# A change to a kernel

A Trainium2 kernel in raw Bass. Each change is traced through the code before it is run; then its result is given, and at the end why.

## The inputs

From the reference program:

~~~python
kernel_name = 'mk_decoder_preln_d1_seqx_r2_f2cef7'
~~~

The reference program's inputs, by name, type and shape:

~~~text
x: float32 [8, 224, 512]
ctx_1024: float32 [8, 750, 512]
mask_1x1xSxS2_fk0: float32 [1, 1, 224, 750]
L0_attn_qkv_w: float32 [1536, 512]
L0_attn_proj_w: float32 [512, 512]
L0_attn_proj_b: float32 [512]
L0_attn_curvature: float32 [1, 4, 1, 1]
L0_xattn_Wq: float32 [512, 512]
L0_xattn_bq: float32 [512]
L0_xattn_Wk: float32 [512, 512]
L0_xattn_bk: float32 [512]
L0_xattn_Wv: float32 [512, 512]
L0_xattn_bv: float32 [512]
L0_xattn_Wo: float32 [512, 512]
L0_xattn_bo: float32 [512]
L0_ffn_w_q: float32 [512, 2048]
L0_ffn_bn_gamma: float32 [2048]
L0_ffn_bn_beta: float32 [2048]
L0_ffn_keys: float32 [8, 128, 2, 128]
L0_ffn_down_embed: float32 [16384, 512]
L0_ffn_up_embed: float32 [16384, 512]
~~~

## The kernel

This version passes the check below. Parts that the changes do not touch are left out, as marked.

~~~python
from contextlib import ExitStack
import concourse.bass as bass
from concourse import mybir
F32 = mybir.dt.float32
U32 = mybir.dt.uint32
ALU = mybir.AluOpType
ACT = mybir.ActivationFunctionType
AX_X = mybir.AxisListType.X
B, S, D = 8, 224, 512
SC = 750
H, HD = 16, 32
N_SDPA, N_HYP, N_COS = 6, 4, 6
N_DOT = N_SDPA + N_COS
HEADS = (*range(N_SDPA), *range(N_SDPA + N_HYP, H), *range(N_SDPA, N_SDPA + N_HYP))
P = 128
KC = D // P
TT = 112
NT = S // TT
CT, NC = 125, SC // 125
HC = SC // 2
HB = 3 * TT
NU = NT * H
HYW = TT + S
LN_EPS = 1e-5
NEG = -3.0e38
SQRT_HD = float(HD) ** 0.5
def spread(ap, axis, n):
    ap = ap.unsqueeze(axis)
    shape = list(ap.shape)
    shape[axis] = n
    return ap.to_broadcast(shape)
class Steps:
    def __init__(self, sem, per):
        self.sem, self.per = sem, per
    def at(self, b, n):
        return b * self.per + n
def self_units():
    return ([(t, h) for t in range(NT) for h in range(N_DOT)]
            + [(t, h) for t in range(NT) for h in range(N_DOT, H)])
UNITS = self_units()
N_SDOT = NT * N_DOT
# ... lines 42 to 44 left out
def build_attention(nc, a, x2_dram):
    with ExitStack() as ctx:
        def sb(name, shape, dt=F32):
            return ctx.enter_context(nc.sbuf_tensor(name, shape, dt))
        def psum(name, shape):
            return ctx.enter_context(nc.psum_tensor(name, shape, F32))
        def sem(name):
            return ctx.enter_context(nc.semaphore(name))
        def steps(name, per):
            return Steps(sem(name), per)
# ... lines 55 to 65 left out
        rot_cos = sb("rot_cos", [TT, NT, HD])
        rot_sin = sb("rot_sin", [TT, NT, HD])
        curv = sb("curv", [P, N_HYP])
# ... lines 69 to 73 left out
        neg_curv = sb("neg_curv", [P, N_HYP])
        inv_curv = sb("inv_curv", [P, N_HYP])
        root_inv_curv = sb("root_inv_curv", [P, N_HYP])
        norm_add = sb("norm_add", [TT, N_COS + N_HYP])
        factor = sb("factor", [TT, 2 * NT, H])
# ... lines 79 to 84 left out
        act_t = sb("act_t", [P, KC, S])
        stats = sb("stats", [TT, NT, 6])
        mean_var = sb("mean_var", [TT, NT, 2])
        var_eps = sb("var_eps", [TT, NT])
        rstd = sb("rstd", [TT, NT])
        qk = sb("qk", [TT, 2 * NT, D + P])
        sums = sb("sums", [TT, 2 * NT, N_COS + N_HYP])
# ... lines 92 to 98 stand in the diff
        prob = ring[:, 3:6, :]
        room = prob.rearrange("p i n -> p (i n)")
        rot_a = room[:, 0:2 * D].rearrange("p (i n) -> p i n", i=2)
        rot_b = room[:, 2 * D:4 * D].rearrange("p (i n) -> p i n", i=2)
        squares = neg_s[:, 0:2, 0:(N_COS + N_HYP) * HD]
        arg = neg_s[:, :, S:S + N_HYP * TT]
        hyp = qk[:, 0:3, 0:N_HYP * TT]
# ... lines 106 to 111 left out
        inv_spread = keys_t[:].rearrange("p c s -> p (c s)")[:, 0:NT * KC * TT].rearrange("p (t n) -> p t n", t=NT)
        ps_s = [psum(f"ps_s{i}", [P, 2, 512]) for i in range(2)]
        bank = [ps_s[0][:, 0, :], ps_s[0][:, 1, :], ps_s[1][:, 0, :], ps_s[1][:, 1, :]]
        ps_t = [psum(f"ps_t{i}", [P, 512]) for i in range(2)]
        ps_o = [psum(f"ps_o{i}", [P, 512]) for i in range(2)]
        def hyp_part(blocks, t, hh):
            return blocks[:, t:2 * t + 1, hh * TT:(hh + 1) * TT]
# ... lines 119 to 150 left out
        hyp_done = steps("hyp_done", N_HYP * NT)
        arg_ready = steps("arg_ready", N_HYP * NT)
# ... lines 153 to 158 left out
        s_done = steps("s_done", N_SDOT)
# ... lines 160 to 183 left out
        def head_rows_of(h):
            return slice(HD * (h % 4), HD * (h % 4 + 1))
# ... lines 186 to 194 left out
        def _(sp):
            def weight(dst, src, loaded):
                sp.dma_start(dst[:], src.rearrange("(c p) n -> p c n", p=P)).then_inc(loaded, 16)
# ... lines 198 to 210 left out
        def _(pe):
            def k_group(b, g, n):
                c, part = g // 2, g % 2
                for kc in range(KC):
                    mm = nc.tensor.matmul(bank[n % 4][:, 0:HC], w_k[:, kc, c * P:(c + 1) * P],
                                          ctx_t[:, kc, part * HC:(part + 1) * HC],
                                          start=(kc == 0), stop=(kc == KC - 1))
                mm.then_inc(k_done.sem, 1)
            def act_transpose(b, t):
                for c in range(KC):
                    mm = nc.tensor.transpose(ps_t[t][:, c * TT:(c + 1) * TT], x_n[:, t, c * P:(c + 1) * P],
                                             ident[0:TT, 0:TT])
                mm.then_inc(act_tr.sem, 1)
            def spread_sums(b, k):
                pe.wait_ge(inv_ready.sem, inv_ready.at(b, k + 1))
                for t in range(NT):
                    for c in range(KC):
                        mm = nc.tensor.matmul(ps_t[t][:, c * TT:(c + 1) * TT], head_rows[:, t * KC + c, :], inv_sum[:],
                                              start=True, stop=True)
                    mm.then_inc(inv_spread_done.sem, 1)
            def project(out, w, t, done):
                for kc in range(KC):
                    mm = nc.tensor.matmul(out[0:TT, :], act_t[:, kc, t * TT:(t + 1) * TT], w[:, kc, :],
                                          start=(kc == 0), stop=(kc == KC - 1))
                mm.then_inc(done.sem, 1)
            def v_step(b, m):
                j, kc = m // KC, m % KC
                if kc == 0:
                    if j < 2:
                        pe.wait_ge(arg_ready.sem, arg_ready.at(b, N_HYP * NT))
                    else:
                        pe.wait_ge(v_ready.sem, v_ready.at(b, j - 1))
                mm = nc.tensor.matmul(bank[2 + j % 2][0:CT, :], ctx_t[:, kc, j * CT:(j + 1) * CT], w_v[:, kc, :],
                                      start=(kc == 0), stop=(kc == KC - 1))
                if kc == KC - 1:
                    mm.then_inc(v_done.sem, 1)
            pe.wait_ge(w_k_in, 16)
            pe.wait_ge(pool_consts, 3)
            with pe.Fori(0, B) as b:
# ... lines 250 to 256 left out
                for j in range(3 * NT):
                    t, part = j // 3, j % 3
                    if part == 0:
# ... lines 260 to 264 left out
                    for kc in range(KC):
                        mm = nc.tensor.matmul(bank[j % 4][0:TT, :], act_t[:, kc, t * TT:(t + 1) * TT],
                                              w_qkv[:, kc, part * D:(part + 1) * D],
                                              start=(kc == 0), stop=(kc == KC - 1))
                    mm.then_inc(qkv_done.sem, 1)
                for g, last in zip(range(4, 7), ((vs_ready, 1), (rot_parts, 3), (rot_parts, 4))):
                    pe.wait_ge(last[0].sem, last[0].at(b, last[1]))
                    k_group(b, g, g + 2)
                for g in range(3 * NT):
# ... lines 274 to 284 left out
                    for c in range(KC if r < 2 else 2):
                        src = qk[:, 2 * t + r, c * P:(c + 1) * P] if r < 2 else qk[:, 2 * t + c, D:D + P]
                        mm = nc.tensor.transpose(ps_t[g % 2][:, c * TT:(c + 1) * TT], src, ident[0:TT, 0:TT])
                    mm.then_inc(qk_tr.sem, 1)
                pe.wait_ge(q_turned.sem, q_turned.at(b, 2 * NT))
                pe.wait_ge(k_turned.sem, k_turned.at(b, NT))
                pe.wait_ge(k_ready.sem, k_ready.at(b, 2 * KC))
                for g in range(N_HYP * NT):
                    t, hh = g // N_HYP, g % N_HYP
# ... lines 294 to 303 stand in the diff
                    nk = (t + 1) * TT
                    if u < 2:
# ... lines 306 to 314 stand in the diff
                    if u >= 2:
                        pe.wait_ge(pt_ready.sem, pt_ready.at(b, u - 1))
                    for j in range(t + 1):
                        mm = nc.tensor.transpose(ps_t[u % 2][0:TT, j * TT:(j + 1) * TT],
                                                 prob[:, u % 3, j * TT:(j + 1) * TT], ident[0:TT, 0:TT])
                    mm.then_inc(p_tr.sem, 1)
                def weigh(u):
                    t, h = UNITS[u]
                    pe.wait_ge(pt_ready.sem, pt_ready.at(b, u + 1))
                    for j in range(t + 1):
                        mm = nc.tensor.matmul(out_t(t, h), v_s[:, j, h * HD:(h + 1) * HD],
                                              prob_t[0:TT, u % 2, j * TT:(j + 1) * TT], start=(j == 0), stop=(j == t))
                    mm.then_inc(pv_done.sem, 1)
# ... lines 328 to 339 left out
                nc.tensor.transpose(ps_t[0][0:NU, 0:TT], row_sum[:], ident[0:TT, 0:TT]).then_inc(sum_tr.sem, 1)
# ... lines 341 to 343 left out
                for t in range(NT):
                    pe.wait_ge(act_ready.sem, act_ready.at(b, NT + t + 1))
                    project(ps_o[t], w_proj, t, proj_done)
# ... lines 347 to 353 left out
                for c in range(KC):
                    for kc in range(KC):
                        mm = nc.tensor.matmul(bank[c][:, 0:S], w_q[:, kc, c * P:(c + 1) * P], act_t[:, kc, :],
                                              start=(kc == 0), stop=(kc == KC - 1))
                    mm.then_inc(q2_done.sem, 1)
                def cross_scores(p):
                    if p >= 1:
                        pe.wait_ge(cs_masked.sem, cs_masked.at(b, 2 * p))
                    for part in range(2):
                        for u in (2 * p, 2 * p + 1):
                            t, h = u // H, u % H
                            rows = head_rows_of(h)
                            mm = nc.tensor.matmul(ps_s[u % 2][0:TT, part, 0:HC], q_t[rows, h // 4, t * TT:(t + 1) * TT],
                                                  k_t[rows, h // 4, part * HC:(part + 1) * HC], start=True, stop=True)
                            if part == 1:
                                mm.then_inc(cs_done.sem, 1)
                def cross_turn(u):
                    pe.wait_ge(cp_ready.sem, cp_ready.at(b, u + 1))
                    for i in range(2):
                        if u >= 1:
                            pe.wait_ge(cpt_ready.sem, cpt_ready.at(b, 2 * u - 1 + i))
                        for j in range(3):
                            o = (3 * i + j) * CT
                            mm = nc.tensor.transpose(ps_t[i][0:CT, j * TT:(j + 1) * TT], ring[:, u % 6, o:o + CT],
                                                     ident[0:TT, 0:TT])
                        mm.then_inc(cp_tr.sem, 1)
                def cross_weigh(p):
                    for j in range(NC):
                        if j % 3 == 0:
                            pe.wait_ge(cpt_ready.sem, cpt_ready.at(b, 4 * p + 2 + j // 3 + 1))
                        for u in (2 * p, 2 * p + 1):
                            t, h = u // H, u % H
                            mm = nc.tensor.matmul(out_t(t, h), v_c[:, j, h * HD:(h + 1) * HD],
                                                  prob_t[0:CT, u % 2, j * TT:(j + 1) * TT], start=(j == 0),
                                                  stop=(j == NC - 1))
                    mm.then_inc(cpv_done.sem, 1)
# ... lines 390 to 399 left out
                nc.tensor.transpose(ps_t[0][0:NU, 0:TT], row_sum[:], ident[0:TT, 0:TT]).then_inc(sum_tr.sem, 1)
# ... lines 401 to 405 left out
        def _(dve):
# ... lines 407 to 414 left out
            nc.vector.drain()
# ... lines 416 to 418 left out
            nc.vector.drain().then_inc(consts, 1)
            def norm(b, src, k):
                for t in range(NT):
                    nc.vector.bn_stats(stats[:, t, :], src[:, t, :])
                nc.vector.drain()
                for t in range(NT):
                    nc.vector.bn_aggr(mean_var[:, t, :], stats[:, t, :])
                nc.vector.drain()
# ... lines 427 to 429 left out
                for t in range(NT):
                    nc.vector.tensor_scalar(x_n[:, t, :], src[:, t, :], mean_var[:, t, 0:1], rstd[:, t:t + 1],
                                            ALU.subtract, ALU.mult).then_inc(xn_ready.sem, 1)
# ... lines 433 to 441 left out
            def inverses(b, k):
                dve.wait_ge(sum_tr.sem, sum_tr.at(b, k + 1))
                nc.vector.reciprocal(inv_sum[:], ps_t[0][0:NU, 0:TT]).then_inc(inv_ready.sem, 1)
            def outputs(b, k):
# ... lines 446 to 448 left out
                nc.vector.drain()
# ... lines 450 to 454 left out
            with dve.Fori(0, B) as b:
# ... lines 456 to 459 left out
                for r in range(2 * NT):
                    t, part = r // 2, r % 2
# ... lines 462 to 470 left out
                    for s in range(2):
                        last = nc.vector.tensor_tensor(parts[:, :, s, :], src[:, :, 1 - s, :],
                                                       spread(rot_sin[:, t, s * HD // 2:(s + 1) * HD // 2], 1, H),
                                                       ALU.mult)
                    last.then_inc(rot_parts.sem, 1)
                for r in range(2 * NT):
                    dve.wait_ge(sq_ready.sem, sq_ready.at(b, r + 1))
                    nc.vector.tensor_reduce(sums[:, r, :], squares[:, r % 2, :].rearrange("p (h d) -> p h d", d=HD),
                                            AX_X, ALU.add).then_inc(sq_used.sem, 1)
                nc.vector.drain()
# ... lines 481 to 487 left out
                nc.vector.drain()
                nc.vector.reciprocal(factor[:, :, N_SDPA:N_DOT], sums[:, :, 0:N_COS])
                nc.vector.drain()
                nc.vector.tensor_scalar(factor[:, 0:2 * NT:2, N_SDPA:N_DOT], factor[:, 0:2 * NT:2, N_SDPA:N_DOT],
                                        SQRT_HD, None, ALU.mult)
                nc.vector.drain()
# ... lines 494 to 502 left out
                for g in range(N_HYP * NT):
                    t, hh = g // N_HYP, g % N_HYP
                    nk = (t + 1) * TT
# ... lines 506 to 509 left out
                def shift(u):
                    t, h = UNITS[u]
                    nk, off = (t + 1) * TT, t * TT
                    if u < N_SDOT:
                        dve.wait_ge(s_done.sem, s_done.at(b, u + 1))
# ... lines 515 to 520 left out
                    nc.vector.tensor_tensor_reduce(by_tile(neg_s[:, u % 3, 0:nk]), src,
                                                   by_tile(causal[:, off:off + nk]), -1.0, 3.4e38,
                                                   ALU.add, ALU.min, neg_max[:, u:u + 1]).then_inc(s_shifted.sem, 1)
                def turned(u):
                    t, h = UNITS[u]
                    nk = (t + 1) * TT
# ... lines 527 to 531 left out
                for u in range(NU + 3):
# ... lines 533 to 536 left out
                    if RECIP_AT <= u < RECIP_AT + 6:
# ... lines 538 to 540 left out
                        part = hyp[:, i // 2, (i % 2) * 2 * TT:(i % 2 + 1) * 2 * TT]
                        nc.vector.reciprocal(part, part)
                        if i % 2 == 1:
                            nc.vector.drain()
# ... lines 545 to 557 left out
                for t in range(NT):
                    dve.wait_ge(proj_done.sem, proj_done.at(b, t + 1))
                    nc.vector.tensor_tensor(x1[:, t, :], ps_o[t][0:TT, :], x_b[:, t, :], ALU.add)\
                        .then_inc(x1_ready.sem, 1)
                nc.vector.drain()
# ... lines 563 to 567 left out
                for c in range(1, KC, 2):
                    dve.wait_ge(q2_done.sem, q2_done.at(b, c + 1))
                    nc.vector.tensor_scalar(q_t[:, c, :], bank[c][:, 0:S], bq[:, c:c + 1], None, ALU.add)\
                        .then_inc(q2_ready[1].sem, 1)
                def masked(u):
                    t = u // H
# ... lines 574 to 576 left out
                    nc.vector.scalar_tensor_tensor(ring[:, u % 6, :].rearrange("p (i n) -> p i n", i=2),
                                                   ps_s[u % 2][0:TT, :, 0:HC], 1.0 / SQRT_HD,
                                                   mask[:, t, :].rearrange("p (i n) -> p i n", i=2),
                                                   ALU.mult, ALU.mult).then_inc(cs_masked.sem, 1)
                def shifted(u):
                    t = u // H
                    dve.wait_ge(cs_masked.sem, cs_masked.at(b, u + 1))
                    dve.sem_inc(passed_dve, 1)
                    nc.vector.tensor_tensor_reduce(ring[:, u % 6, :], ring[:, u % 6, :], mask_bias[:, t, :], -1.0, 3.4e38,
                                                   ALU.add, ALU.min, neg_max[:, u:u + 1]).then_inc(cs_shifted.sem, 1)
# ... lines 587 to 593 left out
                for t in range(NT):
                    dve.wait_ge(proj_done.sem, proj_done.at(b, NT + t + 1))
                    nc.vector.tensor_tensor(x2[:, t, :], ps_o[t][0:TT, :], x_b[:, t, :], ALU.add)\
                        .then_inc(x2_ready.sem, 1)
        @block.scalar
        def _(act):
            for dst, src in ((mask, a["mask"].rearrange("(t p) s -> p t s", p=TT)),
# ... lines 601 to 605 left out
                act.dma_start(dst[:], src).then_inc(tables_in, 16)
# ... lines 607 to 609 left out
            def k_out(b, g, n):
                act.wait_ge(k_done.sem, k_done.at(b, g + 1))
                c, part = g // 2, g % 2
                nc.scalar.activation(k_t[:, c, part * HC:(part + 1) * HC], bank[n % 4][:, 0:HC], ACT.Identity,
                                     bias=bk[:, c:c + 1]).then_inc(k_ready.sem, 1)
            nc.scalar.drain().then_inc(consts, 1)
            with act.Fori(0, B) as b:
                for g in range(4):
                    k_out(b, g, g)
                for t in range(NT):
                    j = 3 * t + 2
                    act.wait_ge(qkv_done.sem, qkv_done.at(b, j + 1))
                    nc.scalar.copy(v_s[:, t, :], bank[j % 4][0:TT, :]).then_inc(vs_ready.sem, 1)
# ... lines 623 to 625 left out
                for g in range(5, 7):
                    k_out(b, g, g + 2)
                for g in range(3 * NT):
                    t, r = g // 3, g % 3
                    if r == 1:
                        continue
                    if g == 3:
# ... lines 633 to 642 stand in the diff
                    t, h = UNITS[u]
                    nk = (t + 1) * TT
                    if u == ROOT_AT:
                        act.wait_ge(hyp_sq_ready.sem, hyp_sq_ready.at(b, 1))
                        nc.scalar.activation(hyp, hyp, ACT.Sqrt).then_inc(hyp_root_ready.sem, 1)
                    if u == LN_AT:
                        act.wait_ge(hyp_sum_ready.sem, hyp_sum_ready.at(b, 1))
# ... lines 650 to 653 left out
                    nc.scalar.activation(prob[:, u % 3, 0:nk], neg_s[:, u % 3, 0:nk], ACT.Exp,
                                         bias=neg_max[:, u:u + 1], scale=-1.0,
                                         accum_out=row_sum[:, t * H + h:t * H + h + 1]).then_inc(p_ready.sem, 1)
                for c in range(0, KC, 2):
                    act.wait_ge(q2_done.sem, q2_done.at(b, c + 1))
                    nc.scalar.activation(q_t[:, c, :], bank[c][:, 0:S], ACT.Identity, bias=bq[:, c:c + 1])\
# ... lines 660 to 664 left out
                def cross_turned(u):
                    for i in range(2):
# ... lines 667 to 669 left out
                        nc.scalar.copy(prob_t[0:CT, u % 2, i * HB:(i + 1) * HB], ps_t[i][0:CT, 0:HB])\
                            .then_inc(cpt_ready.sem, 1)
                for u in range(NU):
                    cross_exp(u)
                    if u >= 1:
                        cross_turned(u - 1)
                cross_turned(NU - 1)
                act.wait_ge(x2_ready.sem, x2_ready.at(b, NT))
                act.dma_start(batch_of(x2_v, b), x2[:]).then_inc(x2_stored.sem, 16)
# ... lines 679 to 684 stand in the diff
            pool.wait_ge(pool_consts, 1)
            nc.gpsimd.affine_select(out=ident[:], in_=ident[:], compare_op=ALU.not_equal, fill=1.0, base=0,
                                    pattern=[[-1, P]], channel_multiplier=1).then_inc(pool_consts, 1)
            nc.gpsimd.affine_select(out=head_rows[:].rearrange("r k (g d) -> r k g d", d=HD),
                                    in_=head_rows[:].rearrange("r k (g d) -> r k g d", d=HD),
                                    compare_op=ALU.not_equal, fill=1.0, base=0,
                                    pattern=[[-4, NT * KC], [-1, 4], [0, HD]], channel_multiplier=1)
            nc.gpsimd.affine_select(out=causal[:, 0:TT], in_=causal[:, 0:TT], compare_op=ALU.is_ge, fill=NEG, base=0,
                                    pattern=[[-1, TT]], channel_multiplier=1)
            nc.gpsimd.affine_select(out=causal[:, TT:], in_=causal[:, TT:], compare_op=ALU.is_ge, fill=NEG, base=TT,
                                    pattern=[[-1, S]], channel_multiplier=1).then_inc(pool_consts, 1)
            pool.wait_ge(consts, 2)
            with pool.Fori(0, B) as b:
                def root(k):
                    pool.wait_ge(var_ready.sem, var_ready.at(b, k + 1))
                    nc.gpsimd.tensor_tensor(rstd[:], var_eps[:], minus_half[:], ALU.pow).then_inc(rstd_ready.sem, 1)
                root(0)
                nc.gpsimd.tensor_tensor(x_b[:], x_in[:], spread(proj_b[0:TT, :], 1, NT), ALU.add)\
                    .then_inc(xb_ready.sem, 1)
                for r in range(2 * NT):
                    pool.wait_ge(rot_parts.sem, rot_parts.at(b, r + 1))
                    nc.gpsimd.tensor_tensor(qk[:, r, 0:D], rot_a[:, r % 2, :], rot_b[:, r % 2, :], ALU.add)\
# ... lines 707 to 710 left out
                    heads = qk[:, r, N_SDPA * HD:D]
                    nc.gpsimd.tensor_tensor(squares[:, r % 2, :], heads, heads, ALU.mult).then_inc(sq_ready.sem, 1)
                pool.wait_ge(arg_ready.sem, arg_ready.at(b, N_HYP * NT))
                pool.sem_inc(passed_pool, 1)
                nc.gpsimd.tensor_scalar(hyp, arg, 1.0, None, ALU.add).then_inc(arg1_ready.sem, 1)
                pool.wait_ge(hyp_root_ready.sem, hyp_root_ready.at(b, 1))
                nc.gpsimd.tensor_tensor(hyp, hyp, arg, ALU.add).then_inc(hyp_sum_ready.sem, 1)
                pool.wait_ge(hyp_ln_ready.sem, hyp_ln_ready.at(b, 1))
                pool.sem_inc(passed_pool, 1)
                for hh in range(N_HYP):
                    part = hyp[:, :, hh * TT:(hh + 1) * TT]
                    last = nc.gpsimd.tensor_scalar(part, part, root_inv_curv[0:TT, hh:hh + 1], 1e-6, ALU.mult, ALU.add)
                last.then_inc(hyp_scaled.sem, 1)
                root(1)
                nc.gpsimd.tensor_tensor(x_b[:], x1[:], spread(bo[0:TT, :], 1, NT), ALU.add)\
                    .then_inc(x1b_ready.sem, 1)
HF = 8
KD = 128
NK = 128
TOP = 8
NF = 2 * HF
TOK = B * S
NTF = TOK // P
QC = 4
QN = TOK // QC
# ... lines 736 to 742 stand in the diff
BN_EPS = 1e-5
PICK = NTF * TOP
def build_norm(nc, x2_dram, acc, xn_all, xn_t, ident):
    with ExitStack() as ctx:
        def sb(name, shape, dt=F32):
            return ctx.enter_context(nc.sbuf_tensor("n_" + name, shape, dt))
        def sem(name):
            return ctx.enter_context(nc.semaphore("n_" + name))
# ... lines 751 to 756 left out
        ps_t = [ctx.enter_context(nc.psum_tensor(f"n_ps_t{i}", [P, 512], F32)) for i in range(2)]
# ... lines 758 to 768 left out
        def _(sp):
            for i in range(2):
                n = slice(0, 2) if i == 0 else slice(2, NTF)
# ... lines 772 to 775 left out
        def _(pool):
# ... lines 777 to 779 left out
            with pool.Fori(0, NTF // 2) as i:
# ... lines 781 to 787 left out
        def _(pe):
            pe.sem_inc(turned, 2)
            with pe.Fori(0, NTF // 2) as i:
                for s in range(2):
                    pe.wait_ge(normed, 2 * i + s + 1)
                    pe.wait_ge(turned_out, 2 * i + s + 1)
                    for c in range(KC):
                        mm = nc.tensor.transpose(ps_t[s][:, c * P:(c + 1) * P], xn[:, s, c * P:(c + 1) * P], ident[:])
                    mm.then_inc(turned, 1)
        @block.vector
        def _(dve):
            def tile(n, s, view):
                nc.vector.bn_stats(stats[:], view)
                nc.vector.drain()
                nc.vector.bn_aggr(mean_var[:], stats[:])
                nc.vector.drain()
                nc.vector.tensor_scalar(var_eps[:], mean_var[:, 1:2], LN_EPS, None, ALU.add).then_inc(var_ready, 1)
# ... lines 805 to 807 left out
                nc.vector.tensor_scalar(xn[:, s, :], view, mean_var[:, 0:1], rstd[:], ALU.subtract, ALU.mult)\
# ... lines 809 to 813 left out
            with dve.Fori(1, NTF // 2) as i:
# ... lines 815 to 817 left out
        def _(act):
            act.sem_inc(turned_out, 2)
            with act.Fori(0, NTF // 2) as i:
                for s in range(2):
                    act.wait_ge(turned, 2 * i + s + 1 + 2)
                    nc.scalar.copy(xn_t[:, :, bass.ds((2 * i + s) * P, P)],
                                   ps_t[s][:].rearrange("p (c n) -> p c n", c=KC)).then_inc(turned_out, 1)
def build_experts(nc, a, out, acc, xn_all, xn_t, ident):
    with ExitStack() as ctx:
        def sb(name, shape, dt=F32):
            return ctx.enter_context(nc.sbuf_tensor("e_" + name, shape, dt))
        def psum(name, shape):
            return ctx.enter_context(nc.psum_tensor("e_" + name, shape, F32))
        def sem(name):
            return ctx.enter_context(nc.semaphore("e_" + name))
        rows = sb("rows", [P, RING, HU, 2 * D])
        w_q = sb("w_q", [P, 2, KC, KD])
        keys = sb("keys", [P, 2, NK])
        gamma = sb("gamma", [P, NF])
        beta = sb("beta", [P, NF])
        stats = sb("stats", [P, QC, 6])
# ... lines 839 to 844 left out
        q_t = sb("q_t", [P, TOK])
        best = sb("best", [P, 2, NTF, TOP])
        best_at = sb("best_at", [P, 2, NTF, TOP], U32)
        best_at_f = sb("best_at_f", [P, 2, NTF, TOP])
        pair = q_t[:, 0:NTF * TOP * TOP].rearrange("p (t x y) -> p t x y", x=TOP, y=TOP)
        match = q_t[:].rearrange("p (t k j) -> p t k j", k=TOP, j=TOP)
        top = sb("top", [P, NTF, TOP])
        at = sb("at", [P, NTF, TOP], U32)
        at_xy = sb("at_xy", [P, 2, PICK], U32)
        at_f = sb("at_f", [P, 2, PICK])
        chosen = sb("chosen", [P, 2, PICK])
        eight = sb("eight", [P, TOP])
        soft = sb("soft", [P, NTF, TOP])
        soft_sum = sb("soft_sum", [P, NTF])
        idx_next = sb("idx_next", [P, PICK], U32)
        gate_next = sb("gate_next", [P, PICK])
        idx = sb("idx", [P, PICK], U32)
        gate = sb("gate", [P, PICK])
        hidden = sb("hidden", [P, 2, HU])
        active = sb("active", [P, 2, HU])
        weight = sb("weight", [P, 2, HU])
        diag = sb("diag", [P, TOP, P])
        ps_q = [psum(f"ps_q{i}", [P, 512]) for i in range(QC)]
# ... lines 868 to 879 left out
        soft_in = sem("soft_in")
        soft_out = sem("soft_out")
        idx_ready = sem("idx_ready")
# ... lines 883 to 891 left out
        passed_dve = sem("passed_dve")
        passed_pool = sem("passed_pool")
        def nth(head, half):
            return 2 * head + half
        def uses(slot):
            return (NV - 1 - slot) // RING + 1
        def first(head):
# ... lines 899 to 934 stand in the diff
        def _(sp):
            sp.dma_start(gamma[:], a["gamma"]).then_inc(small_in, 16)
            sp.dma_start(beta[:], a["beta"]).then_inc(small_in, 16)
            w_v = a["ffn_wq"].rearrange("(c p) (f n) -> f p c n", p=P, n=KD)
            k_v = a["keys_t"].rearrange("p (f n) -> f p n", n=NK)
            def block_in(head, half):
                f = head + half * HF
# ... lines 942 to 947 left out
            for h in range(HF - 1):
# ... lines 949 to 951 left out
            for t in range(NTF):
                sp.wait_ge(acc_done, NTF * (HF - 1) + t + 1 + 2)
                sp.dma_start(out.rearrange("b s d -> (b s) d")[t * P:(t + 1) * P, :], acc[:, t, :])\
                    .then_inc(out_stored, 16)
            sp.wait_ge(out_stored, 16 * NTF)
        @block.gpsimd
        def _(pool):
            nc.gpsimd.iota(eight[:], [[1, TOP]], channel_multiplier=0, allow_small_or_imprecise_dtypes=True)\
                .then_inc(iota_ready, 1)
            table = a["experts"]
            for h in range(HF):
                pool.wait_ge(idx_ready, h + 1)
                pool.sem_inc(passed_pool, 1)
                for v in range(NV):
                    if v % (NV // 2) == 0:
                        part = slice(v // (NV // 2) * PICK // 2, (v // (NV // 2) + 1) * PICK // 2)
                        nc.gpsimd.tensor_copy(idx[:, part], idx_next[:, part]).then_inc(idx_here, 1)
                        pool.wait_ge(idx_here, 2 * h + v // (NV // 2) + 1)
                    last = v - RING if v >= RING else v + (NV - 1 - v) // RING * RING - NV
                    pool.wait_ge(rows_used, NV * h + last + 1 + RING)
                    pool.sem_inc(passed_pool, 1)
                    for k in range(HU):
                        e = v * HU + k
                        pool.indirect_dma_start(rows[:, v % RING, k, :], None, table[:, :],
# ... lines 976 to 978 left out
        def _(pe):
            def project(head, half, c):
# ... lines 981 to 983 left out
                if not (first(head) and half == 0):
                    pe.wait_ge(q_ready, QC * (n - 1) + c + 1)
                for kc in range(KC):
                    mm = nc.tensor.matmul(ps_q[c][:, 0:QN], w_q[:, half, kc, :], xn_t[:, kc, c * QN:(c + 1) * QN],
                                          start=(kc == 0), stop=(kc == KC - 1))
                mm.then_inc(q_done, 1)
            def match_keys(head, half, g):
                n = nth(head, half)
                pe.wait_ge(q_ready, QC * n + min(g + 2, QC))
                if not (first(head) and half == 0 and g < 2):
                    pe.wait_ge(searched, NG * n + g - 1)
                for i in group(g):
                    mm = nc.tensor.matmul(ps_m[g % 2][:, (i % TPB) * NK:(i % TPB + 1) * NK],
                                          q_t[:, i * P:(i + 1) * P], keys[:, half, :], start=True, stop=True)
                mm.then_inc(sims_made, 1)
            def steps(head, k):
                for stage, half, part in PE_STEPS.get(k, ()):
# ... lines 1001 to 1008 stand in the diff
                    mm = nc.tensor.matmul(ps_out[t % 2][:], diag[:, HU * (v % ND) + k, :], rows[:, v % RING, k, D:],
                                          start=(s == 0 and k == 0), stop=(s == SPT - 1 and k == HU - 1))
                mm.then_inc(rows_used, 1)
            pe.sem_inc(rows_used, RING)
            run_heads(steps, unit, lambda: None)
        @block.vector
        def _(dve):
            def count(head, half, c):
                dve.wait_ge(q_done, QC * nth(head, half) + c + 1)
                nc.vector.bn_stats(stats[:, c, :], ps_q[c][:, 0:QN])
                if c == QC - 1:
                    nc.vector.drain()
                    nc.vector.bn_aggr(mean_var[:], stats[:].rearrange("p c n -> p (c n)"))
                    nc.vector.drain()
                    nc.vector.tensor_scalar(var_eps[:], mean_var[:, 1:2], BN_EPS, None, ALU.add).then_inc(bn_var, 1)
            def affine(head, half):
                f = head + half * HF
                dve.wait_ge(bn_std, nth(head, half) + 1)
                nc.vector.reciprocal(rstd[:], std[:])
                nc.vector.drain()
                nc.vector.tensor_tensor(scale[:], rstd[:], gamma[:, bass.ds(f, 1)], ALU.mult)
                nc.vector.drain()
                nc.vector.tensor_tensor(shift[:], mean_var[:, 0:1], scale[:], ALU.mult)
                nc.vector.drain()
                nc.vector.tensor_tensor(shift[:], beta[:, bass.ds(f, 1)], shift[:], ALU.subtract)\
                    .then_inc(affine_ready, 1)
            def search(head, half, g):
                dve.wait_ge(sims_made, NG * nth(head, half) + g + 1)
                dve.sem_inc(passed_dve, 1)
                def sims(i):
                    return ps_m[g % 2][:, (i % TPB) * NK:(i % TPB + 1) * NK]
                for i in group(g):
                    nc.vector.max(best[:, half, i, :], sims(i))
                nc.vector.drain()
# ... lines 1043 to 1086 stand in the diff
                        count(head, half, part)
                    elif stage == "affine":
                        affine(head, half)
# ... lines 1090 to 1098 stand in the diff
                dve.wait_ge(rows_used, NV * h + SPT * (t + 1) + RING)
                nc.vector.tensor_tensor(acc[:, t, :], acc[:, t, :], ps_out[t % 2][:], ALU.add).then_inc(acc_done, 1)
            def unit(h, t, s, step):
                v = SPT * t + s
                b = v % 2
                dve.wait_ge(rows_in[v % RING], 16 * HU * (uses(v % RING) * h + v // RING + 1))
                for k in range(HU):
                    down = rows[:, v % RING, k, 0:D]
                    last = nc.vector.tensor_tensor_reduce(down, down, xn_all[:, t, :], 1.0, 0.0, ALU.mult, ALU.add,
                                                          hidden[:, b, k:k + 1])
                last.then_inc(hidden_ready, 1)
                if v == 0:
# ... lines 1111 to 1120 stand in the diff
            dve.sem_inc(acc_done, 2)
            dve.wait_ge(small_in, 32)
            dve.wait_ge(iota_ready, 1)
            run_heads(steps, unit, lambda: add_rows(HF - 1, NTF - 1))
        @block.scalar
        def _(act):
            def root(head, half):
                act.wait_ge(bn_var, nth(head, half) + 1)
                nc.scalar.activation(std[:], var_eps[:], ACT.Sqrt).then_inc(bn_std, 1)
            def affine(head, half):
# ... lines 1131 to 1134 left out
                for c in range(QC):
                    nc.scalar.activation(q_t[:, c * QN:(c + 1) * QN], ps_q[c][:, 0:QN], ACT.Identity,
                                         bias=shift[:], scale=scale[:]).then_inc(q_ready, 1)
            def soften(head):
                act.wait_ge(soft_in, head + 1)
                nc.scalar.activation(soft[:], soft[:], ACT.Exp).then_inc(soft_out, 1)
            def steps(head, k):
                for stage, half, part in ACT_STEPS.get(k, ()):
                    if stage == "root":
                        root(head, half)
                    elif stage == "affine":
                        affine(head, half)
                    else:
                        soften(head)
            def unit(h, t, s, step):
                v = SPT * t + s
                b = v % 2
                act.wait_ge(hidden_ready, NV * h + v + 1)
                nc.scalar.activation(active[:, b, :], hidden[:, b, :], ACT.Gelu_apprx_tanh).then_inc(active_ready, 1)
                act.wait_ge(weight_ready, NV * h + v + 1)
                act.wait_ge(rows_used, NV * h + v - ND + 1 + RING)
# ... lines 1156 to 1163 stand in the diff
    build_attention(nc, a, x2_dram)
    with ExitStack() as ctx:
        def sb(name, shape):
            return ctx.enter_context(nc.sbuf_tensor(name, shape, F32))
        acc = sb("acc", [P, NTF, D])
        xn_all = sb("xn_all", [P, NTF, D])
        xn_t = sb("xn_t", [P, KC, TOK])
# ... lines 1171 to 1182 left out
def kernel(**inputs):
# ... lines 1184 to 1187 left out
    rows = np.concatenate([np.arange(h * HD, (h + 1) * HD) for h in HEADS])
    qkv = inputs["L0_attn_qkv_w"].reshape(3, D, D)[:, rows, :].reshape(3 * D, D)
    half = HD // 2
    freqs = np.outer(np.arange(S, dtype=np.float32),
                     1.0 / 10000.0 ** (np.arange(0, HD, 2, dtype=np.float32) / HD)).astype(np.float32)
    cos, sin = np.cos(freqs).astype(np.float32), np.sin(freqs).astype(np.float32)
    arrays = {
        "x": inputs["x"],
        "ctx_t": inputs["ctx_1024"].transpose(0, 2, 1),
        "mask": inputs["mask_1x1xSxS2_fk0"].reshape(S, SC),
        "w_qkv_t": qkv.T,
        "w_proj_t": inputs["L0_attn_proj_w"][:, rows].T,
        "proj_b": inputs["L0_attn_proj_b"],
        "curv": np.broadcast_to(inputs["L0_attn_curvature"].reshape(1, N_HYP), (P, N_HYP)),
# ... lines 1202 to 1209 left out
        "keys_t": inputs["L0_ffn_keys"].transpose(3, 2, 0, 1).reshape(KD, NF * NK),
# ... lines 1211 to 1215 left out
    out = nc.dram_tensor("out_0", (B, S, D), mb.dt.float32, kind="ExternalOutput").ap()
    build(nc, aps, out)
    return run(nc, [{"in_" + k: v for k, v in arrays.items()}], core_ids=[0]).results[0]["out_0"]
~~~

## The check

Each version is built for the chip and then run in the instruction-level simulator with its race detector on. The run must end, and the outputs must be finite and agree with the reference within bounds. A version can fail by a data race, a semaphore race, a deadlock, NaN or inf, wrong values, a read of memory that it has not written, or a refusal by the build. The simulator fills memory that was never written with NaN and refuses most reads of bytes that still belong to an earlier tile. The race detector takes semaphore waits and drains, with what follows from them, as order. Queue order serves between TensorE's matmuls and transposes, except in the row-tile case below; on another engine it does not order a compute instruction's write after an earlier compute instruction's read, whatever the distance. It also counts as data races, when nothing orders them, two engines on one PSUM bank and 32-partition quadrant, reads included; two matmuls from different row tiles of one tiling mode into one bank and quadrant; and two Pool instructions in which different Q7 cores both read or both write the same 16 partitions, the cores being counted from each operand's start partition. A wait on an engine's compute instruction covers its earlier compute instructions. Most reads of SBUF or PSUM bytes last written under another tensor's name are refused, padding included.

## Change 1, to the kernel above

~~~diff
--- before.py
+++ after.py
@@ -92,7 +92,8 @@
         norms = sb("norms", [TT, 2 * NT, N_COS + N_HYP])
         v_s = sb("v_s", [TT, NT, D])
         keys_t = sb("keys_t", [P, KC + 1, S])
-        q_t = sb("q_t", [P, KC + 1, S])
+        q_m = sb("q_m", [P, H + N_HYP, S])
+        q_t = sb("q_t", [P, KC, S])
         ring = sb("ring", [TT, 6, SC])
         neg_s = ring[:, 0:3, :]
         neg_max = sb("neg_max", [TT, NU])
@@ -294,10 +295,9 @@
                     nk = (t + 1) * TT
                     if g >= N_HYP:
                         pe.wait_ge(arg_ready.sem, arg_ready.at(b, g - N_HYP + 1))
-                    rows = head_rows_of(hh)
                     for c in (KC - 1, KC):
-                        mm = nc.tensor.matmul(bank[hh][0:TT, 0:nk], q_t[rows, c, t * TT:(t + 1) * TT],
-                                              keys_t[rows, c, 0:nk], start=(c == KC - 1), stop=(c == KC))
+                        mm = nc.tensor.matmul(bank[hh][0:TT, 0:nk], q_m[:, 4 * c + hh, t * TT:(t + 1) * TT],
+                                              keys_t[:, c, 0:nk], start=(c == KC - 1), stop=(c == KC))
                     mm.then_inc(hyp_done.sem, 1)
                 def scores(u):
                     t, h = UNITS[u]
@@ -306,9 +306,8 @@
                         pe.wait_ge(arg_ready.sem, arg_ready.at(b, N_HYP + u + 1))
                     else:
                         pe.wait_ge(s_shifted.sem, s_shifted.at(b, u - 1))
-                    rows = head_rows_of(h)
-                    nc.tensor.matmul(bank[u % 2][0:TT, 0:nk], q_t[rows, h // 4, t * TT:(t + 1) * TT],
-                                     keys_t[rows, h // 4, 0:nk], start=True, stop=True).then_inc(s_done.sem, 1)
+                    nc.tensor.matmul(bank[u % 2][0:TT, 0:nk], q_m[:, h, t * TT:(t + 1) * TT],
+                                     keys_t[:, h // 4, 0:nk], start=True, stop=True).then_inc(s_done.sem, 1)
                 def turn(u):
                     t, h = UNITS[u]
                     pe.wait_ge(p_ready.sem, p_ready.at(b, u + 1))
@@ -633,10 +632,12 @@
                         k_out(b, 7, 9)
                     act.wait_ge(qk_tr.sem, qk_tr.at(b, g + 1))
                     cols = slice(t * TT, (t + 1) * TT)
-                    if r == 0:
-                        last = nc.scalar.copy(q_t[:, 0:KC, cols], ps_t[g % 2][:, 0:KC * TT].rearrange("p (c n) -> p c n", n=TT))
-                    else:
-                        nc.scalar.copy(q_t[:, KC, cols], ps_t[g % 2][:, 0:TT])
+                    for i in range(4):
+                        rows = slice(HD * i, HD * (i + 1))
+                        dst = q_m[rows, i:H:4, cols] if r == 0 else q_m[rows, H + i:H + i + 1, cols]
+                        n = KC if r == 0 else 1
+                        last = nc.scalar.copy(dst, ps_t[g % 2][rows, 0:n * TT].rearrange("p (c n) -> p c n", n=TT))
+                    if r == 2:
                         last = nc.scalar.copy(keys_t[:, KC, cols], ps_t[g % 2][:, TT:2 * TT])
                     last.then_inc(q_turned.sem, 1)
                 for u in range(NU):
@@ -679,6 +680,7 @@
             act.wait_ge(x2_stored.sem, 16 * (B + 1))
         @block.gpsimd
         def _(pool):
+            nc.gpsimd.memset(q_m[:], 0.0)
             nc.gpsimd.memset(ident[:], 0.0)
             nc.gpsimd.memset(head_rows[:], 0.0)
             nc.gpsimd.memset(causal[:], 0.0).then_inc(pool_consts, 1)
@@ -736,7 +738,7 @@
 TPB = 4
 NG = -(-NTF // TPB)
 RING = 6
-HU = 4
+HU = TOP // 2
 SPT = TOP // HU
 NV = NTF * SPT
 ND = TOP // HU
@@ -899,36 +901,43 @@
             return head == 0
         def group(g):
             return range(g * TPB, min(NTF, (g + 1) * TPB))
-        PE_STEPS = {**{c: [("project", 0, c)] for c in range(QC)},
-                    **{6 + c: [("project", 1, c), ("match", 0, c)] for c in range(QC)},
-                    12: [("match", 1, 0), ("match", 1, 1)], 14: [("match", 1, 2), ("match", 1, 3)]}
-        DVE_STEPS = {1: [("count", 0, 0)], 2: [("count", 0, 1)], 3: [("count", 0, 2)], 4: [("count", 0, 3)],
-                     5: [("affine", 0, 0)],
-                     7: [("search", 0, 0), ("count", 1, 0)], 8: [("search", 0, 1), ("count", 1, 1)],
-                     9: [("search", 0, 2), ("count", 1, 2)], 10: [("search", 0, 3), ("count", 1, 3)],
-                     11: [("affine", 1, 0)],
-                     13: [("search", 1, 0), ("search", 1, 1)],
-                     15: [("search", 1, 2), ("search", 1, 3), ("pairs", 0, 0)], 16: [("choice", 0, 0)]}
-        ACT_STEPS = {4: [("root", 0, 0)], 5: [("affine", 0, 0)], 10: [("root", 1, 0)], 11: [("affine", 1, 0)],
-                     15: [("soften", 0, 0)]}
-        N_STEPS = 17
-        LEAD = 6
+        PE_STEPS = {0: [("project", 0, 0)], 2: [("project", 0, 1)], 4: [("project", 0, 2)], 6: [("project", 0, 3)],
+                    10: [("project", 1, 0)], 12: [("project", 1, 1)], 14: [("project", 1, 2)], 16: [("project", 1, 3)],
+                    11: [("match", 0, 0)], 13: [("match", 0, 1)], 15: [("match", 0, 2)], 17: [("match", 0, 3)],
+                    22: [("match", 1, 0)], 23: [("match", 1, 1)], 25: [("match", 1, 2)], 27: [("match", 1, 3)]}
+        DVE_STEPS = {2: [("count", 0, 0)], 4: [("count", 0, 1)], 6: [("count", 0, 2)], 8: [("count", 0, 3)],
+                     10: [("affine", 0, 0)],
+                     12: [("count", 1, 0)], 14: [("count", 1, 1)], 16: [("count", 1, 2)], 18: [("count", 1, 3)],
+                     13: [("search", 0, 0)], 15: [("search", 0, 1)], 17: [("search", 0, 2)], 19: [("search", 0, 3)],
+                     20: [("affine", 1, 0)],
+                     24: [("search", 1, 0)], 25: [("search", 1, 1)], 27: [("search", 1, 2)], 29: [("search", 1, 3)],
+                     30: [("pairs", 0, 0)], 31: [("pairs", 0, 1)], 32: [("pairs", 0, 2)],
+                     33: [("choice", 0, 0)], 34: [("choice", 0, 1)], 35: [("choice", 0, 2)], 36: [("choice", 0, 3)],
+                     37: [("choice", 0, 4)]}
+        ACT_STEPS = {8: [("root", 0, 0)], 10: [("affine", 0, 0)], 18: [("root", 1, 0)], 20: [("affine", 1, 0)],
+                     32: [("soften", 0, 0)]}
+        N_STEPS = 38
+        LEAD = 18
+        def steps_in(h, v):
+            if h == 0 and 2 * v < N_STEPS:
+                return [(1, 2 * v), (1, 2 * v + 1)]
+            found = []
+            if h > 0 and h + 1 < HF and v + LEAD < N_STEPS:
+                found.append((h + 1, v + LEAD))
+            if h + 2 < HF and v >= NV - LEAD:
+                found.append((h + 2, v - NV + LEAD))
+            return found
         def tile_before(h, t):
             return (h, t - 1) if t >= 1 else (h - 1, NTF - 1)
         def run_heads(steps, unit, finish):
             for k in range(N_STEPS):
                 steps(0, k)
-            for k in range(LEAD):
-                steps(1, k)
             for h in range(HF):
-                for t in range(NTF):
+                for v in range(NV):
                     def step():
-                        if h + 1 < HF and t + LEAD < N_STEPS:
-                            steps(h + 1, t + LEAD)
-                        if h + 2 < HF and t >= NTF - LEAD:
-                            steps(h + 2, t - NTF + LEAD)
-                    for s in range(SPT):
-                        unit(h, t, s, step)
+                        for head, k in steps_in(h, v):
+                            steps(head, k)
+                    unit(h, v // SPT, v % SPT, step)
             finish()
         block = ctx.enter_context(nc.Block())
         @block.sync
@@ -1001,8 +1010,8 @@
                     (project if stage == "project" else match_keys)(head, half, part)
             def unit(h, t, s, step):
                 v = SPT * t + s
+                step()
                 if s == 0:
-                    step()
                     pe.wait_ge(acc_done, NTF * h + t + 1)
                 for k in range(HU):
                     pe.wait_ge(diag_ready, HU * (NV * h + v) + k + 1)
@@ -1043,44 +1052,47 @@
                 for i in group(g):
                     last = nc.vector.max_index(best_at[:, half, i, :], best[:, half, i, :], sims(i))
                 last.then_inc(searched, 1)
-            def pairs(head):
-                nc.vector.drain()
-                nc.vector.tensor_tensor(pair, spread(best[:, 0], 3, TOP), spread(best[:, 1], 2, TOP), ALU.add)
-                nc.vector.tensor_copy(best_at_f[:], best_at[:])
-                nc.vector.drain()
-                for t in range(NTF):
-                    nc.vector.max(top[:, t, :], pair[:, t].rearrange("p x y -> p (x y)"))
-                nc.vector.drain()
-                for t in range(NTF):
-                    nc.vector.max_index(at[:, t, :], top[:, t, :], pair[:, t].rearrange("p x y -> p (x y)"))
-                nc.vector.tensor_tensor(soft[:], top[:], spread(top[:, :, 0], 2, TOP), ALU.subtract)\
-                    .then_inc(soft_in, 1)
-            def choice(head):
-                nc.vector.drain()
-                flat = at[:].rearrange("p t k -> p (t k)")
-                nc.vector.tensor_scalar(at_xy[:, 0, :], flat, 3, None, ALU.logical_shift_right)
-                nc.vector.tensor_scalar(at_xy[:, 1, :], flat, TOP - 1, None, ALU.bitwise_and)
-                nc.vector.drain()
-                nc.vector.tensor_copy(at_f[:], at_xy[:])
+            def pairs(head, part):
+                nc.vector.drain()
+                flat = pair.rearrange("p t x y -> p t (x y)")
+                if part == 0:
+                    nc.vector.tensor_tensor(pair, spread(best[:, 0], 3, TOP), spread(best[:, 1], 2, TOP), ALU.add)
+                    nc.vector.tensor_copy(best_at_f[:], best_at[:])
+                elif part == 1:
+                    for t in range(NTF):
+                        nc.vector.max(top[:, t, :], flat[:, t])
+                else:
+                    nc.vector.tensor_tensor(soft[:], top[:], spread(top[:, :, 0], 2, TOP), ALU.subtract)\
+                        .then_inc(soft_in, 1)
+                    for t in range(NTF):
+                        nc.vector.max_index(at[:, t, :], top[:, t, :], flat[:, t])
+            def choice(head, part):
                 nc.vector.drain()
                 found = match.rearrange("p t k j -> p (t k) j")
-                nc.vector.tensor_tensor(found, spread(at_f[:].rearrange("p s n -> p (s n)"), 2, TOP),
-                                        spread(eight[:], 1, 2 * PICK), ALU.is_equal)
-                nc.vector.drain()
-                nc.vector.tensor_tensor(match, match, spread(best_at_f[:].rearrange("p s t j -> p (s t) j"), 2, TOP),
-                                        ALU.mult)
-                nc.vector.drain()
-                nc.vector.tensor_reduce(chosen[:].rearrange("p s n -> p (s n)"), found, AX_X, ALU.add)
-                nc.vector.drain()
-                dve.wait_ge(soft_out, head + 1)
-                nc.vector.tensor_reduce(soft_sum[:], soft[:], AX_X, ALU.add)
-                nc.vector.scalar_tensor_tensor(idx_next[:], chosen[:, 0, :], float(NK), chosen[:, 1, :], ALU.mult,
-                                               ALU.add).then_inc(idx_ready, 1)
-                nc.vector.drain()
-                nc.vector.reciprocal(soft_sum[:], soft_sum[:])
-                nc.vector.drain()
-                nc.vector.tensor_tensor(gate_next[:].rearrange("p (t k) -> p t k", k=TOP), soft[:],
-                                        spread(soft_sum[:], 2, TOP), ALU.mult)
+                if part == 0:
+                    flat = at[:].rearrange("p t k -> p (t k)")
+                    nc.vector.tensor_scalar(at_xy[:, 0, :], flat, 3, None, ALU.logical_shift_right)
+                    nc.vector.tensor_scalar(at_xy[:, 1, :], flat, TOP - 1, None, ALU.bitwise_and)
+                    nc.vector.drain()
+                    nc.vector.tensor_copy(at_f[:], at_xy[:])
+                elif part == 1:
+                    nc.vector.tensor_tensor(found, spread(at_f[:].rearrange("p s n -> p (s n)"), 2, TOP),
+                                            spread(eight[:], 1, 2 * PICK), ALU.is_equal)
+                elif part == 2:
+                    nc.vector.tensor_tensor(match, match, spread(best_at_f[:].rearrange("p s t j -> p (s t) j"), 2, TOP),
+                                            ALU.mult)
+                elif part == 3:
+                    nc.vector.tensor_reduce(chosen[:].rearrange("p s n -> p (s n)"), found, AX_X, ALU.add)
+                else:
+                    nc.vector.scalar_tensor_tensor(idx_next[:], chosen[:, 0, :], float(NK), chosen[:, 1, :], ALU.mult,
+                                                   ALU.add).then_inc(idx_ready, 1)
+                    dve.wait_ge(soft_out, head + 1)
+                    nc.vector.tensor_reduce(soft_sum[:], soft[:], AX_X, ALU.add)
+                    nc.vector.drain()
+                    nc.vector.reciprocal(soft_sum[:], soft_sum[:])
+                    nc.vector.drain()
+                    nc.vector.tensor_tensor(gate_next[:].rearrange("p (t k) -> p t k", k=TOP), soft[:],
+                                            spread(soft_sum[:], 2, TOP), ALU.mult)
             def steps(head, k):
                 for stage, half, part in DVE_STEPS.get(k, ()):
                     if stage == "count":
@@ -1090,9 +1102,9 @@
                     elif stage == "search":
                         search(head, half, part)
                     elif stage == "pairs":
-                        pairs(head)
+                        pairs(head, part)
                     else:
-                        choice(head)
+                        choice(head, part)
             def add_rows(h, t):
                 if h < 0:
                     return
@@ -1111,10 +1123,9 @@
                     nc.vector.drain()
                     nc.vector.tensor_copy(gate[:], gate_next[:])
                     nc.vector.drain()
-                if s == 0:
-                    step()
                 if s == SPT - 1:
                     add_rows(*tile_before(h, t))
+                step()
                 dve.wait_ge(active_ready, NV * h + v + 1)
                 nc.vector.tensor_tensor(weight[:, b, :], active[:, b, :], gate[:, HU * v:HU * (v + 1)], ALU.mult)\
                     .then_inc(weight_ready, 1)
@@ -1156,8 +1167,7 @@
                 for k in range(HU):
                     nc.scalar.activation(diag[:, HU * (v % ND) + k, :], ident[:], ACT.Copy, scale=weight[:, b, k:k + 1])\
                         .then_inc(diag_ready, 1)
-                if s == 0:
-                    step()
+                step()
             run_heads(steps, unit, lambda: None)
 def build(nc, a, out):
     x2_dram = nc.dram_tensor("x2_dram", [TOK, D], F32, kind="Internal").ap()
~~~

### Trace

1. The diff, hunk by hunk.
 - `q_m` [128, 20, 224] is added, and `q_t` shrinks to KC slots.
 - Hyperbolic scores and `scores(u)` read `q_m[:, slot]` and `keys_t` over all 128 partitions instead of 32 rows.
 - ACT turns q into `q_m` with four quadrant copies; `q_turned` gets the same count.
 - Pool memsets `q_m` to 0.
 - `HU = TOP // 2`.
 - The step tables become finer (38 steps, `LEAD = 18`), with a new `steps_in(h, v)`. `run_heads` iterates v over NV.
 - PE, DVE and ACT units call `step()` at every v, and its place moves.
 - `pairs` and `choice` split into parts over `q_t`, `top`, `at`, `soft`, `match`, `idx_next`, `gate_next`.

2. Slots of `q_m`. `q_m[rows, i:H:4, cols]` has slots i, i+4, i+8, i+12, so chunk c of quadrant i lands in slot 4c+i, the head h with h//4=c and h%4=i. Source and destination are both [32, 4, 112]. For r=2, slot 16+i takes [32, 1, 112]. The hyperbolic read is `4 * c + hh`: c=3 gives 12+hh and c=4 gives 16+hh. The indices agree. ACT reads and writes start at partitions 0, 32, 64, 96.

3. Are the other 96 rows of each slot defined? `nc.gpsimd.memset(q_m[:], 0.0)` precedes the ident memset, and the third `pool_consts` increment follows it on Pool. PE runs `pe.wait_ge(pool_consts, 3)` before any transpose, and ACT's copies wait on `qk_tr`. The memset is therefore ordered before ACT's writes, and later copies touch only the matching quadrant. `keys_t[:, c]` was already used in all four quadrants by the four heads of a chunk, so zero does not multiply unwritten bytes.

4. Reuse in batch b+1. ACT's copies wait on `qk_tr` of b+1, issued by PE after all its score matmuls of b, which covers those reads. `last.then_inc(q_turned.sem, 1)` fires 2*NT times, which matches `q_turned.at(b, 2 * NT)`.

5. Space. `q_m` adds 17920 bytes per partition and `q_t` drops 896. Many allocations of this phase are left out, so no total can be formed.

6. Constants of the expert phase. TOK = 8*224 = 1792, NTF = 14, HU = 4 as before, SPT = 2, NV = 28, ND = 2, NG = 4, HF = 8, NV - LEAD = 10.

7. Does `steps_in` cover every step of every head once? Heads are taken in turn.
 - Head 0: `for k in range(N_STEPS): steps(0, k)`, complete.
 - Head 1: at h=0, `2 * v < N_STEPS` holds for v=0..18, returning (1,0)..(1,37), complete.
 - Head 3, as a general case: at h=1, v=10..27 appends (3,0)..(3,17); at h=2, v=0..19 appends (3,18)..(3,37). Complete.
 - Head 2: at h=1, v=0..19 gives (2,18)..(2,37). Its first 18 steps must come from h=0, v=10..27. But for v=10..18 the function has already executed `return [(1, 2 * v), (1, 2 * v + 1)]`. Only v=19..27 reach the append, giving (2,9)..(2,17).
 So (2,0)..(2,8) are never emitted.

8. What those steps hold. PE steps 0, 2, 4, 6 are `project` of head 2, half 0, chunks 0..3. DVE steps 2, 4, 6, 8 are its `count`. ACT step 8 is its `root`. All nine are missing on all three engines, since the function is common to them.

9. Could the waits pass anyway? nth(2,0) = 4. DVE at h=0, v=20 runs (2,10) = `affine`: `dve.wait_ge(bn_std, nth(head, half) + 1)` asks for 5. `bn_std` is raised once per `root`; heads 0 and 1 give 4. The next root is (2,1) at step 18, in ACT's unit h=1, v=0.

10. Does ACT reach it? At h=0, v=20, ACT runs (2,10) = `affine`, whose half-done lines are partly left out. Even if it got through that, its next unit v=21 has `act.wait_ge(hidden_ready, NV * h + v + 1)`, that is 22. DVE raises `hidden_ready` only in its own unit v=21, and it is stuck inside unit v=20 before `weight_ready` of v=20. ACT itself needs `act.wait_ge(weight_ready, 21)` in unit 20, before its `step()`. DVE's `step()` comes before that weight write, so ACT stops there and never reaches step 18.

11. PE at (2,10) has `project(2, 1, 0)`, which waits `q_ready` for QC*(5-1)+1 = 17. Heads 0 and 1 raise it 4 halves times 4 = 16. PE stops too, at the start of its unit v=20. No printed increment can bring any of these counts up.

12. Does something fail before unit 20? For the head 1 interleave at h=0, DVE step 10 (v=5) waits on a `root` from ACT's v=4. PE step 11 (v=5) waits on ACT's `affine` at the end of its v=5, which needs `rows_used` only up to unit 4. DVE step 13 (v=6) uses the match of v=5. PE's match 2 at step 15 needs `searched` from DVE's step 13. This interleave advances.

13. The split stages. `pairs` and `choice` both open with `nc.vector.drain()`, so part 1 reads a drained `pair`, part 2 a drained `top`, and part 1 of choice overwrites `q_t` after the drained `max_index` reads. `soft_in` precedes ACT's Exp, and `dve.wait_ge(soft_out, head + 1)` precedes the soft sum. `idx_next` is rewritten at v=18, after the `rows_in` wait of v=18, which follows Pool's second `idx` copy made at v=14. These places close.

14. Weighing. The attention rewrite holds by the printed lines, apart from a space total that cannot be formed. The certain fault is the early return that drops steps 0..8 of head 2: DVE waits for `bn_std` 5 when only 4 can come, ACT waits for `weight_ready` 21 and PE for `q_ready` 17. The forecast is a hang in head 0's unit 20, on every schedule.

Verdict before the run: it deadlocks (chance of passing: 2 in 100).

### Result

The version deadlocked.

~~~text
DeadlockException: Deadlock detected!
simulate(): machine quiescent with 22 timeline(s) still parked — deadlock:
  Core 0: ACT waits for DVE, DVE waits for ACT.
  The program has branches, so an instruction said to be still to come may never run.
  Core 0: ACT is stuck at I-12402 (EventSemaphore, just before kernel.py:1168): e_weight_ready (Sem197) is 20 and must be >= 21. DVE I-9535 (TensorTensor, kernel.py:1130) would add 1, but comes 7 instructions after I-9527, where DVE is stuck; 203 more instructions would add to it.
  Core 0: DVE is stuck at I-9527 (Reciprocal, kernel.py:1036): e_bn_std (Sem179) is 4 and must be >= 5. ACT I-12478 (Activation, kernel.py:1140) would add 1, but comes 59 instructions after I-12402, where ACT is stuck; 10 more instructions would add to it.
  Core 0: SP is stuck at I-3196 (DMACopy, kernel.py:952): e_sims_made (Sem182) is 16 and must be >= 20. PE I-6800 (Matmult, kernel.py:1005) would add 1, but comes 13 instructions after I-6782, where PE is stuck; 47 more instructions would add to it.
  Core 0
~~~

## Trying a fix

Steps 7 and 9 found this: the early return in `steps_in` drops head 2's steps 0 to 8, so DVE waits for `e_bn_std` 5 at 4 and ACT for `e_weight_ready` 21 at 20. SP's `e_sims_made` 16 against 20 is also head 2's missing matching. Both heads' steps must be emitted.

~~~diff
--- before.py
+++ after.py
@@ -920,7 +920,7 @@
         LEAD = 18
         def steps_in(h, v):
+            found = []
             if h == 0 and 2 * v < N_STEPS:
-                return [(1, 2 * v), (1, 2 * v + 1)]
-            found = []
+                found += [(1, 2 * v), (1, 2 * v + 1)]
             if h > 0 and h + 1 < HF and v + LEAD < N_STEPS:
                 found.append((h + 1, v + LEAD))
~~~

Units 10 to 18 of head 0 now emit (2,0) to (2,8) after head 1's pair. `project(2, 0, c)` waits for `q_ready` 13 to 16, raised by ACT at unit 10; counts follow two units later, and `root` at unit 18 serves `affine` at unit 20. Head 2 first writes `q_t` there, after head 1's choice ends at unit 18. The left-out load waits and the unrun later heads are the main risk; no space is added. Chance of passing: 86 in 100.

The patched version passed the check.

The pass confirms that issuing head 2's steps 0 to 8 beside head 1's ends the deadlock; the patched version was not run on a chip. The patch cures the fault and gives up no part of the change. One reading in the try is false: "head 2's missing matching". The dropped steps hold no `match`; head 2's begins at step 11, which was scheduled for unit 21 and not reached. The forecast's risk about left-out load waits did not materialise.

## Why change 1 failed

The rule comes from the code: each step of each head must be issued once, and the instruction that raises a wait's count must not itself sit behind that wait. Before the change, `run_heads` issued head 1's first `LEAD` steps ahead of the loop, and `step()` tested both later heads without returning between the tests. A chip would hang too, since the Trainium skill's page on debugging hangs lists unsatisfiable semaphore waits as a cause (not run).

The trace in hindsight. Step 7 decided it, and step 9 gave the count for DVE.

Step 10 says "At h=0, v=20, ACT runs (2,10) = `affine`". ACT stops in that unit at `weight_ready`, before its `step()`, as the same step then states and the message confirms. Step 12 says "needs `rows_used` only up to unit 4". At v = 5 ACT waits for 28·0 + 5 - 2 + 1 + 6 = 10, of which 6 are the opening increment, so 4 finished units, the last being v = 3. Step 13 says "`idx_next` is rewritten at v=18". That holds for h = 0; from h = 1 on, step 37 falls at v = 19, still after the second copy at v = 14.

Step 11's PE wait, 16 against 17, is computed rightly, but left-out lines precede it and the printed message does not show PE's semaphore. The patched version's pass settles step 5's open space total.

To carry over. When a schedule function decides which pipeline steps run in each unit, list for every head the steps it returns, above all the first heads, where an early return can swallow steps of a later head that share those units.
